# A change to a kernel

A Trainium2 kernel in Tile for eight cores. Each change is traced through the code before it is run; then its result is given, and at the end why.

## The inputs

From the reference program:

~~~python
kernel_name = 'mk_seq_preln_d1_jaxref_r8_ee266e'
~~~

The reference program's inputs, by name, type and shape, before any split over the cores:

~~~text
L0_attn_x: bfloat16 [16, 256, 256]
L0_attn_w_q_down: bfloat16 [192, 256]
L0_attn_q_norm_w: bfloat16 [192]
L0_attn_w_q_nope: bfloat16 [2048, 192]
L0_attn_w_q_rope: bfloat16 [1024, 192]
L0_attn_w_kv_down: bfloat16 [64, 256]
L0_attn_kv_norm_w: bfloat16 [64]
L0_attn_w_k_nope: bfloat16 [2048, 64]
L0_attn_w_v_up: bfloat16 [2048, 64]
L0_attn_w_k_rope: bfloat16 [64, 256]
L0_attn_w_o: bfloat16 [256, 2048]
L0_ffn_up_kernel: bfloat16 [256, 1024]
L0_ffn_up_bias: bfloat16 [1024]
L0_ffn_down_kernel: bfloat16 [1024, 256]
L0_ffn_down_bias: bfloat16 [256]
~~~

## The kernel

This version passes the check below.

~~~python
from contextlib import ExitStack
import numpy as np
import ml_dtypes
import concourse.bass as bass
import concourse.tile as tile
from concourse import mybir
from concourse.kernels.custom_comms.mesh import tile_mesh_allgather_device
from concourse.libnrt import PhysicalAddress, get_dma_mask_from_physical, logical_to_physical_core_id
ALL = ("core_a", "core_b", "hbm")
GROUPS = [list(range(8))]
F32 = mybir.dt.float32
BF = mybir.dt.bfloat16
I32 = mybir.dt.int32
U16 = mybir.dt.uint16
AF = mybir.ActivationFunctionType
OP = mybir.AluOpType
AX = mybir.AxisListType
SHIFT = 55.0
SCALE = 192.0 ** -0.5
def input_shard_spec():
    return {
        "L0_attn_x": (ALL, None, None),
        "L0_attn_w_v_up": (ALL, None),
        "L0_attn_w_o": (None, ALL),
        "L0_ffn_up_kernel": (None, ALL),
        "L0_ffn_down_kernel": (ALL, None),
    }
def _tables():
    inv = 1.0 / 10000.0 ** (np.arange(0, 64, 2, dtype=np.float32) / 64.0)
    fr = np.arange(256, dtype=np.float32)[:, None] * inv[None, :]
    cos, sin = np.cos(fr), np.sin(fr)
    q = np.stack([np.tile(cos.T, (4, 1)), np.tile(sin.T, (4, 1))], axis=1)
    k = np.stack([cos.reshape(2, 128, 32), sin.reshape(2, 128, 32)], axis=0)
    k = k.transpose(2, 1, 0, 3)
    k = np.ascontiguousarray(k).astype(np.float32).reshape(128, 128)
    first = np.concatenate([np.eye(128).astype(ml_dtypes.bfloat16).view(np.float32), k], axis=1)
    return np.ascontiguousarray(first), q.astype(ml_dtypes.bfloat16)
def kernel(tc, ins, outs):
    nc = tc.nc
    out = outs[0]
    x = ins["L0_attn_x"]
    cst_np, qtab_np = _tables()
    cst_d = nc.inline_tensor(cst_np, name="cst")
    qtab_d = nc.inline_tensor(qtab_np, name="qtab")
    with (
        tc.sbuf_pool(name="const", bufs=1) as cp,
        tc.sbuf_pool(name="work", bufs=2) as wk,
        ExitStack() as stack,
    ):
        early = ExitStack()
        banks = {}
        for name in ("o", "m0", "m1"):
            banks[name] = stack.enter_context(tc.psum_pool(name=f"ps_{name}", bufs=1))
        for name in ("s0", "s1", "s2", "s3"):
            banks[name] = early.enter_context(tc.psum_pool(name=f"ps_{name}", bufs=1))
        def C(shape, dt, name):
            return cp.tile(shape, dt, name=name)
        def bank(i, shape, dt, name):
            return banks[i].tile(shape, dt, name=name, tag="p")
        turn = [0]
        held = [None]
        def psm(shape, dt, name):
            turn[0] ^= 1
            return bank(held[0] or ("m1", "m0")[turn[0]], shape, dt, name)
        def pso(shape, dt, name):
            return bank("o", shape, dt, name)
        cst = C([128, 192], F32, "cst")
        ident = cst[:, 0:64].bitcast(BF)
        ktab = cst[:, 64:192].rearrange("p (t c d) -> p t c d", t=2, c=2)
        x_sb = C([128, 4, 256], BF, "x_sb")
        natq = C([96, 2, 256], BF, "natq")
        natk = C([128, 256], BF, "natk")
        wqp = C([128, 3104], BF, "wq")
        wq = wqp[:, 0:3072].rearrange("p (h e q) -> p h e q", h=8, e=2)
        wk_ = C([128, 8, 2, 64], BF, "wk_")
        wr = C([128, 8, 192], BF, "wr")
        qtab = C([128, 2, 256], BF, "qtab_sb")
        nw = C([128, 256], BF, "nw")
        upb = C([8, 128], BF, "upb")
        upw = C([128, 2, 128], BF, "upw")
        dnw = C([128, 256], BF, "dnw")
        wv = C([128, 2, 64], BF, "wv")
        wo = C([128, 2, 256], BF, "wo")
        dbias = C([128, 256], BF, "dbias")
        def row(name, n):
            return ins[name][:].rearrange("(a b) -> a b", a=1).broadcast_to([128, n])
        xr = x[:, :, :].rearrange("b (s p) h -> p (b s) h", p=128)
        nc.sync.dma_start(out=x_sb[:, 0:2, :], in_=xr[:, 0:2, :])
        nc.scalar.dma_start(out=cst[:], in_=cst_d[:, :])
        nc.sync.dma_start(out=natq[:], in_=ins["L0_attn_w_q_down"][:, :].rearrange("(a p) h -> p a h", p=96))
        nc.sync.dma_start(out=natk[0:64, :], in_=ins["L0_attn_w_kv_down"][:, :])
        nc.sync.dma_start(out=natk[64:128, :], in_=ins["L0_attn_w_k_rope"][:, :])
        nc.sync.dma_start(out=wr[:], in_=ins["L0_attn_w_q_rope"][:, :].rearrange("(r j) q -> r j q", j=8))
        nc.sync.dma_start(out=x_sb[:, 2:4, :], in_=xr[:, 2:4, :])
        nc.sync.dma_start(out=wq, in_=ins["L0_attn_w_q_nope"][:, :].rearrange("(h p e) q -> p h e q", p=128, e=2))
        nc.sync.dma_start(out=wk_[:], in_=ins["L0_attn_w_k_nope"][:, :].rearrange("(h p e) q -> p h e q", p=128, e=2))
        nc.gpsimd.dma_start(out=nw[:, 0:192], in_=row("L0_attn_q_norm_w", 192))
        nc.gpsimd.dma_start(out=nw[:, 192:256], in_=row("L0_attn_kv_norm_w", 64))
        nc.gpsimd.dma_start(out=dnw[:], in_=ins["L0_ffn_down_kernel"][:, :])
        nc.gpsimd.dma_start(out=upw[:], in_=ins["L0_ffn_up_kernel"][:, :].rearrange("(k p) f -> p k f", p=128))
        nc.sync.dma_start(out=qtab[:], in_=qtab_d[:, :, :])
        nc.sync.dma_start(out=wo[:], in_=ins["L0_attn_w_o"][:, :].rearrange("(k p) v -> p k v", p=128))
        nc.sync.dma_start(out=wv[:], in_=ins["L0_attn_w_v_up"][:, :].rearrange("(h v) l -> v h l", v=128))
        nc.sync.dma_start(out=upb[:], in_=ins["L0_ffn_up_bias"][:].rearrange("(a b) -> a b", a=8))
        nc.sync.dma_start(out=dbias[:], in_=row("L0_ffn_down_bias", 256))
        nshift = C([128, 1], F32, "nshift")
        eps5 = C([128, 1], F32, "eps5")
        eps6 = C([128, 1], F32, "eps6")
        nhalf = C([128, 4], F32, "nhalf")
        ones = C([128, 1], BF, "ones")
        kt_tok = C([128, 4, 129], BF, "kt_tok")
        st = C([128, 4, 6], F32, "st")
        mv = C([128, 4, 2], F32, "mv")
        rs1 = C([128, 4], F32, "rs1")
        xn = C([128, 4, 256], BF, "xn")
        xnT = C([128, 2, 512], BF, "xnT")
        cqT = C([96, 2, 512], BF, "cqT")
        Kp = C([128, 512], BF, "Kp")
        ss = C([128, 4, 2], F32, "ss")
        rr = C([128, 4, 2], F32, "rr")
        wT = C([128, 2, 320], BF, "wT")
        junk = C([128, 256], BF, "junk")
        R = C([96, 2, 2, 16, 4, 8], BF, "R")
        M = C([96, 2, 1024], BF, "M")
        vcol = C([128, 8], F32, "vcol")
        pack = C([128, 768], BF, "pack")
        pall = C([128, 8, 768], BF, "pall")
        heads, Qps, abs_, t1s, t3s = [], [], [], [], []
        for b in range(2):
            heads.append(C([128, 16, 256], BF, f"Qp{b}"))
            Qps.append(heads[b][:].rearrange("p (g h) q -> p h g q", h=4))
            abs_.append(C([128, 2, 4, 256], BF, f"ab{b}"))
            t1s.append(C([128, 4, 256], BF, f"t1{b}"))
            t3s.append(C([128, 4, 256], BF, f"t3{b}"))
        def rsqrt_cols(dst, src, n, eps):
            nc.vector.tensor_scalar(dst, src, eps, None, op0=OP.add)
            nc.gpsimd.tensor_tensor(dst, dst, nhalf[:, 0:n], op=OP.pow)
        def rsqrt_act(dst, src, n, eps):
            lt = wk.tile([128, n], F32, name="lt")
            nc.scalar.activation(lt[:], src, AF.Ln, bias=(eps5 if eps == 1e-5 else eps6)[:], scale=1.0)
            nc.scalar.activation(dst, lt[:], AF.Exp, scale=-0.5)
        def ln1_stats(b, parts=(0, 1)):
            for i in parts:
                t = 2 * b + i
                nc.vector.bn_stats(st[:, t, :], x_sb[:, t, :])
                nc.vector.bn_aggr(mv[:, t, :], st[:, t, :])
        def ln1_rsqrt(b):
            rsqrt_act(rs1[:, 2 * b:2 * b + 2], mv[:, 2 * b:2 * b + 2, 1], 2, 1e-5)
        def ln1_apply(b):
            for t in (2 * b, 2 * b + 1):
                nc.vector.tensor_scalar(xn[:, t, :], x_sb[:, t, :], mv[:, t, 0:1], rs1[:, t:t + 1], op0=OP.subtract, op1=OP.mult)
        def down_weights():
            for kk in range(2):
                p = bank(("s0", "s1")[kk], [128, 320], BF, "wTp")
                cs = slice(kk * 128, kk * 128 + 128)
                for a in range(2):
                    nc.tensor.transpose(p[:, a * 96:a * 96 + 96], natq[:, a, cs], ident[0:96, 0:96])
                nc.tensor.transpose(p[:, 192:320], natk[:, cs], ident)
                nc.scalar.copy(wT[:, kk, :], p[:])
        def x_transposed(b):
            p = bank("m0", [128, 2, 256], BF, "xnTp")
            for i in range(2):
                for kk in range(2):
                    nc.tensor.transpose(p[:, kk, i * 128:i * 128 + 128], xn[:, 2 * b + i, kk * 128:kk * 128 + 128], ident)
            nc.vector.tensor_copy(xnT[:, :, b * 256:b * 256 + 256], p[:])
        def proj_mm(b, bk):
            pr = pso([128, 2, 512], F32, "pr")
            prs = [pr[:, i, 0:256] for i in range(2)]
            pk = bank(bk, [128, 2, 64], F32, "prk")
            for i in range(2):
                t = 2 * b + i
                for kk in range(2):
                    nc.tensor.matmul(prs[i], lhsT=xnT[:, kk, t * 128:t * 128 + 128], rhs=wT[:, kk, 0:256], start=(kk == 0), stop=(kk == 1))
            for i in range(2):
                t = 2 * b + i
                for kk in range(2):
                    nc.tensor.matmul(pk[:, i, :], lhsT=xnT[:, kk, t * 128:t * 128 + 128], rhs=wT[:, kk, 256:320], start=(kk == 0), stop=(kk == 1))
            return prs, pk
        def proj_norm(b, prs):
            for i in range(2):
                t = 2 * b + i
                nc.scalar.activation(junk[:, 0:192], prs[i][:, 0:192], AF.Square, scale=192.0 ** -0.5, accum_out=ss[:, t, 0:1])
                nc.scalar.activation(junk[:, 192:256], prs[i][:, 192:256], AF.Square, scale=0.125, accum_out=ss[:, t, 1:2])
            s2 = ss[:, 2 * b:2 * b + 2, :].rearrange("p t c -> p (t c)")
            r2 = rr[:, 2 * b:2 * b + 2, :].rearrange("p t c -> p (t c)")
            rsqrt_act(r2, s2, 4, 1e-6)
        def rope_k(b, pk):
            m1 = wk.tile([128, 2, 2, 32], F32, name="m1")
            m2 = wk.tile([128, 2, 2, 32], F32, name="m2")
            for i in range(2):
                prk = pk[:, i, :].rearrange("p (a d) -> p a d", a=2)
                cosb = ktab[:, i, 0:1, :].broadcast_to([128, 2, 32])
                sinb = ktab[:, i, 1:2, :].broadcast_to([128, 2, 32])
                nc.vector.tensor_tensor(m1[:, i], prk, cosb, op=OP.mult)
                nc.vector.tensor_tensor(m2[:, i], prk, sinb, op=OP.mult)
            kk_ = kt_tok[:, 2 * b:2 * b + 2, :]
            nc.gpsimd.tensor_tensor(kk_[:, :, 0:32], m1[:, :, 0, :], m2[:, :, 1, :], op=OP.subtract)
            nc.gpsimd.tensor_tensor(kk_[:, :, 32:64], m1[:, :, 1, :], m2[:, :, 0, :], op=OP.add)
        cqs = [C([128, 192], BF, f"cq{t}") for t in range(4)]
        def latents_q(b, prs):
            for i in range(2):
                nc.vector.scalar_tensor_tensor(cqs[2 * b + i][:], prs[i][:, 0:192], rr[:, 2 * b + i, 0:1], nw[:, 0:192], op0=OP.mult, op1=OP.mult)
        def latents_qT(b, p2):
            for i in range(2):
                for c in range(2):
                    nc.tensor.transpose(p2[:, c, i * 128:i * 128 + 128], cqs[2 * b + i][:, c * 96:c * 96 + 96], ident)
            nc.vector.tensor_copy(cqT[:, :, b * 256:b * 256 + 256], p2[:])
        def latents_kv(b, prs):
            for i in range(2):
                t = 2 * b + i
                nc.vector.scalar_tensor_tensor(kt_tok[:, t, 64:128], prs[i][:, 192:256], rr[:, t, 1:2], nw[:, 192:256], op0=OP.mult, op1=OP.mult)
        def keys(b, p3):
            for i in range(2):
                nc.tensor.transpose(p3[:, i * 128:i * 128 + 128], kt_tok[:, 2 * b + i, 0:128], ident)
            nc.scalar.copy(Kp[:, b * 256:b * 256 + 256], p3[:])
        def rope_weights_mm(c, bk):
            pb = bank(bk, [96, 8, 128], BF, "pb")
            for j in range(8):
                nc.tensor.transpose(pb[:, j, :], wr[:, j, c * 96:c * 96 + 96], ident)
            return pb
        def rope_weights_out(c, a, pb, copy):
            sv = pb[:].rearrange("p j (h a d) -> p a h d j", h=16, a=2)
            copy(R[:, c, a], sv[:, a])
        def absorbed_weights(c, bk):
            pa = bk()
            for J in range(8):
                for e in range(2):
                    for h2 in range(2):
                        ps = slice(64 * h2, 64 * h2 + 64)
                        o = J * 384 + e * 192 + c * 96
                        nc.tensor.matmul(pa[h2][:, J * 64:J * 64 + 64], lhsT=wqp[ps, o:o + 128], rhs=wk_[ps, J, e, :], start=(e == 0), stop=(e == 1))
            Mv = M[:, c, :].rearrange("p (j h l) -> p j h l", j=8, h=2)
            for h2 in range(2):
                nc.scalar.copy(Mv[:, :, h2, :], pa[h2][0:96, :].rearrange("p (j l) -> p j l", j=8))
        def rope_mm(b, g, dst):
            bs = slice(b * 256, b * 256 + 256)
            for a in range(2):
                for c in range(2):
                    l = R[:, c, a, 4 * g:4 * g + 4].rearrange("p h d j -> p (h d j)")
                    nc.tensor.matmul(dst[:, a, :], lhsT=l, rhs=cqT[:, c, bs], start=(c == 0), stop=(c == 1))
            return dst
        def rope_out(b, g, dst):
            nc.scalar.copy(abs_[b][:, :, g, :], dst)
        def rope_rot(b, g2, eng=None, fast=False):
            gs = slice(2 * g2, 2 * g2 + 2)
            A, B = abs_[b][:, 0, gs, :], abs_[b][:, 1, gs, :]
            t1, t3 = t1s[b], t3s[b]
            cosb = qtab[:, 0:1, :].broadcast_to([128, 2, 256])
            sinb = qtab[:, 1:2, :].broadcast_to([128, 2, 256])
            t2 = wk.tile([128, 2, 256], BF, name="t2")
            t4 = wk.tile([128, 2, 256], BF, name="t4")
            Q = Qps[b]
            eng = eng or nc.vector
            def place(a, e, ta, tb, op):
                for h4 in range(4):
                    ps = slice(32 * h4, 32 * h4 + 32)
                    dst = Q[32 * a:32 * a + 32, h4, gs, :]
                    if h4 == 0:
                        e.tensor_tensor(ta[:, gs], ta[:, gs], tb[:], op=op)
                    (nc.gpsimd if fast and h4 % 2 else nc.sync).dma_start(out=dst, in_=ta[ps, gs])
            nc.vector.tensor_tensor(t1[:, gs], A, cosb, op=OP.mult)
            nc.vector.tensor_tensor(t2[:], B, sinb, op=OP.mult)
            place(0, nc.vector, t1, t2, OP.subtract)
            eng.tensor_tensor(t3[:, gs], B, cosb, op=OP.mult)
            eng.tensor_tensor(t4[:], A, sinb, op=OP.mult)
            place(1, eng, t3, t4, OP.add)
        def latent_mm(b, jj, dst):
            bs = slice(b * 256, b * 256 + 256)
            for j in range(2):
                J = jj * 2 + j
                for c in range(2):
                    nc.tensor.matmul(dst[:, j, :], lhsT=M[:, c, J * 128:J * 128 + 128], rhs=cqT[:, c, bs], start=(c == 0), stop=(c == 1))
            return dst
        def latent_out(b, jj, dst, copy):
            Q2 = Qps[b][:, :, jj, :].rearrange("p (j e) q -> p e j q", e=2)
            for e in range(2):
                copy(Q2[64:128, e], dst[64 * e:64 * e + 64])
        def latent_pair_out(b, p, dst, copy):
            Q2 = Qps[b][:, :, 2 * p:2 * p + 2, :].rearrange("p (j e) g q -> p e g j q", e=2)
            for e in range(2):
                copy(Q2[64:128, e], dst[64 * e:64 * e + 64])
        wt_ = C([128, 16, 32], BF, "wt_")
        wa = C([128, 16, 32], BF, "wa")
        qa = C([128, 16, 32], BF, "qa")
        hi = C([128, 512], BF, "hi")
        lo = C([128, 512], BF, "lo")
        lo2 = C([128, 512], BF, "lo2")
        g4 = C([128, 16, 32], BF, "g4")
        g5 = C([128, 4, 128], BF, "g5")
        sclb = C([128, 16], BF, "sclb")
        iscb = C([128, 16], BF, "iscb")
        g5f = g5[:].rearrange("p a b -> p (a b)").bitcast(U16)
        wtf = wt_[:].rearrange("p a b -> p (a b)").bitcast(U16)
        def quant_a():
            pq = bank("s0", [128, 4, 128], BF, "pq")
            for kk in range(2):
                nc.tensor.transpose(pq[:, 2 + kk, :], dnw[:, kk * 128:kk * 128 + 128], ident)
            for kk in range(2):
                nc.tensor.transpose(pq[:, kk, :], upw[:, kk, :], ident)
            nc.vector.tensor_copy(wt_[:].rearrange("p a b -> p (a b)"), pq[:].rearrange("p a b -> p (a b)"))
        amax = C([128, 16], F32, "amax")
        isc = C([128, 16], F32, "isc")
        p2e = C([128, 16], F32, "p2e")
        def quant_b():
            nc.vector.tensor_scalar(wa[:].rearrange("p a b -> p (a b)").bitcast(U16), wtf, 0x7FFF, None, op0=OP.bitwise_and)
            nc.vector.tensor_reduce(amax[:], wa[:], axis=AX.X, op=OP.max)
        def quant_b2():
            nc.vector.tensor_scalar(amax[:], amax[:], 1e-30, None, op0=OP.max)
            nc.vector.tensor_scalar(p2e[:].bitcast(I32), amax[:].bitcast(I32), 0x7F800000, None, op0=OP.bitwise_and)
            nc.vector.tensor_scalar(sclb[:], p2e[:], 0.25, None, op0=OP.mult)
            nc.vector.reciprocal(isc[:], sclb[:])
            nc.vector.tensor_copy(iscb[:], isc[:])
            nc.gpsimd.tensor_tensor(qa[:], wa[:], iscb[:].unsqueeze(2).broadcast_to([128, 16, 32]), op=OP.mult)
        def quant_c():
            qf = qa[:].rearrange("p a b -> p (a b)")
            nc.vector.tensor_scalar(lo[:], qf, 0.25, 0.5, op0=OP.is_ge, op1=OP.mult)
            nc.vector.tensor_scalar(lo2[:], qf, 0.75, 0.5, op0=OP.is_ge, op1=OP.mult)
            nc.vector.tensor_scalar(hi[:], qf, 1.0, None, op0=OP.max)
            nc.vector.tensor_scalar(hi[:].bitcast(U16), hi[:].bitcast(U16), 0x20, None, op0=OP.add)
            nc.vector.tensor_scalar(hi[:].bitcast(U16), hi[:].bitcast(U16), 0xFFC0, None, op0=OP.bitwise_and)
            nc.vector.tensor_scalar(hi[:], hi[:], 6.0, -1.0, op0=OP.min, op1=OP.add)
            nc.vector.tensor_scalar(g5f, wtf, 0x8000, None, op0=OP.bitwise_and)
            nc.gpsimd.tensor_tensor(lo[:], lo[:], lo2[:], op=OP.add)
            nc.gpsimd.tensor_tensor(hi[:], hi[:], lo[:], op=OP.add)
            nc.gpsimd.tensor_tensor(g4[:], hi[:].rearrange("p (a b) -> p a b", a=16), sclb[:].unsqueeze(2).broadcast_to([128, 16, 32]), op=OP.mult)
        def quant_sign():
            nc.vector.tensor_tensor(g5f, g5f, g4[:].rearrange("p a b -> p (a b)").bitcast(U16), op=OP.bitwise_or)
        def quant_d(pz):
            for kk in range(4):
                nc.tensor.transpose(pz[:, kk, :], g5[:, kk, :], ident)
            nc.vector.tensor_copy(pack[:, 0:512], pz[:].rearrange("p a b -> p (a b)"))
        woT = C([128, 2, 256], BF, "woT")
        def value_weights_a(pw):
            for h in range(2):
                for kk in range(2):
                    nc.tensor.transpose(pw[:, h, kk * 128:kk * 128 + 128], wo[:, kk, h * 128:h * 128 + 128], ident)
            nc.vector.tensor_copy(woT[:], pw[:])
        def value_weights_b(pn):
            nc.tensor.matmul(pn[0:64, :], lhsT=wv[:, 0, :], rhs=woT[:, 0, :], start=True, stop=True)
            nc.tensor.matmul(pn[64:128, :], lhsT=wv[:, 1, :], rhs=woT[:, 1, :], start=True, stop=True)
            nc.vector.tensor_copy(pack[:, 512:768], pn[:])
        def up_bias(vps):
            nc.tensor.transpose(vps[:], upb[:], ident[0:8, 0:8])
            nc.vector.tensor_copy(vcol[:], vps[:])
        warm = C([128, 512], BF, "warm")
        def keep_warm(n, bk="m1"):
            pwm = bank(bk, [128, 512], F32, "pwm")
            for _ in range(n):
                nc.tensor.matmul(pwm[:], lhsT=warm[:, 0:128], rhs=warm[:], start=True, stop=True)
        ET = mybir.EngineType
        stack.enter_context(tc.manual_schedule(engines={ET.PE, ET.Activation, ET.DVE, ET.Pool}))
        nc.scalar.preload_act_table_set("natural_log_exp_and_others")
        nc.vector.memset(warm[:], 0.0)
        nc.gpsimd.memset(ones[:], 1.0)
        nc.vector.memset(eps5[:], 1e-5)
        nc.vector.memset(eps6[:], 1e-6)
        nc.vector.memset(nshift[:], -SHIFT)
        nc.vector.memset(wqp[:, 3072:3104], 0.0)
        nc.gpsimd.memset(kt_tok[:, :, 128:129], 1.0)
        nc.gpsimd.memset(nhalf[:], -0.5)
        V = nc.vector.tensor_copy
        A = nc.scalar.copy
        HB = [128, 2, 256]
        keep_warm(5)
        ln1_stats(0)
        ln1_rsqrt(0)
        ln1_apply(0)
        down_weights()
        keep_warm(1)
        x_transposed(0)
        ln1_stats(1, (0,))
        pb0 = rope_weights_mm(0, "s2")
        prs0, pk0 = proj_mm(0, "s3")
        for a in range(2):
            rope_weights_out(0, a, pb0, V)
        ln1_stats(1, (1,))
        quant_a()
        pb1 = rope_weights_mm(1, "s1")
        proj_norm(0, prs0)
        for a in range(2):
            rope_weights_out(1, a, pb1, A)
        keep_warm(2)
        latents_q(0, prs0)
        latents_qT(0, bank("m0", [96, 2, 256], BF, "p2"))
        latents_kv(0, prs0)
        rope_k(0, pk0)
        ln1_rsqrt(1)
        r0 = rope_mm(0, 0, bank("s2", HB, F32, "pr2")[:])
        r1 = rope_mm(0, 1, bank("m1", HB, F32, "pr2")[:])
        rope_out(0, 0, r0)
        rope_out(0, 1, r1)
        def m_pair():
            t = pso([128, 2, 512], F32, "pa")
            return [t[:, 0], t[:, 1]]
        absorbed_weights(0, m_pair)
        quant_b()
        rope_rot(0, 0, fast=True)
        absorbed_weights(1, lambda: [bank(n, [128, 512], F32, "pa")[:] for n in ("s0", "s3")])
        keys(0, bank("s1", [128, 256], BF, "p3"))
        ln1_apply(1)
        value_weights_a(bank("m0", [128, 2, 256], BF, "pw"))
        r2 = rope_mm(0, 2, bank("s2", HB, F32, "pr2")[:])
        r3 = rope_mm(0, 3, bank("m1", HB, F32, "pr2")[:])
        l0 = latent_mm(0, 0, bank("s0", HB, F32, "pl")[:])
        l1 = latent_mm(0, 1, bank("s3", HB, F32, "pl")[:])
        latent_out(0, 0, l0, A)
        latent_out(0, 1, l1, A)
        rope_out(0, 2, r2)
        rope_out(0, 3, r3)
        x_transposed(1)
        quant_b2()
        prs1, pk1 = proj_mm(1, "m0")
        rope_k(1, pk1)
        rope_rot(0, 1, fast=True)
        early.close()
        ps_s_stack = ExitStack()
        ps_s = ps_s_stack.enter_context(tc.psum_pool(name="ps_s", bufs=2, reuse_waits="tile"))
        rl = C([128, 2, 4, 2, 4], F32, "rl")
        x2 = C([128, 4, 256], F32, "x2")
        xn2 = C([128, 4, 256], BF, "xn2")
        xn2T = C([128, 2, 512], BF, "xn2T")
        y = C([128, 4, 256], BF, "y")
        OT0 = C([128, 8, 256], BF, "OT0")
        OT1 = C([128, 8, 256], BF, "OT1")
        OTs = (OT0, OT1)
        Ps = {}
        Ons = {}
        def S(k, kt):
            b, g2, hp = k // 4, k % 4 // 2, k % 2
            if kt == 0:
                Ps[k] = wk.tile([128, 2, 2, 2, 256], BF, name="P", bufs=4)
            sc = ps_s.tile([128, 2, 512], F32, name="sc", tag="s")
            for i in range(2):
                nc.tensor.matmul(
                    sc[:, i, :].rearrange("p (g q) -> p g q", g=2), lhsT=Kp[:, b * 256 + kt * 128:b * 256 + kt * 128 + 128],
                    rhs=Qps[b][:, 2 * hp + i, 2 * g2:2 * g2 + 2, :],
                    start=True, stop=True,
                )
            nc.scalar.activation(Ps[k][:, kt].rearrange("p h g q -> p (h g q)"), sc[:].rearrange("p h q -> p (h q)"), AF.Exp, bias=nshift[:], scale=SCALE)
        def AV(k, alloc=None):
            b, P = k // 4, Ps[k]
            Ons[k] = wk.tile([128, 2, 4, 64], BF, name="On", bufs=3)
            o = (alloc or pso)([128, 2, 512], F32, "o")
            ov = o[:, :, 0:260].rearrange("p t (h l) -> p t h l", h=4)
            for qt in range(2):
                for gi in range(2):
                    for hi_ in range(2):
                        for kt in range(2):
                            nc.tensor.matmul(
                                ov[:, qt, 2 * gi + hi_, :], lhsT=P[:, kt, hi_, gi, qt * 128:qt * 128 + 128],
                                rhs=kt_tok[:, 2 * b + kt, 64:129], start=(kt == 0), stop=(kt == 1),
                            )
            r = rl[:, b, k % 4, :, :]
            nc.vector.reciprocal(r, ov[:, :, :, 64])
            nc.vector.tensor_tensor(Ons[k][:], ov[:, :, :, 0:64], r.unsqueeze(3).broadcast_to([128, 2, 4, 64]), op=OP.mult)
        def T(k, bk=None, copy=None):
            b, g2, hp = k // 4, k % 4 // 2, k % 2
            pt = bank(bk, [128, 2, 2, 128], BF, "pt") if bk else psm([128, 2, 2, 128], BF, "pt")
            for gi in range(2):
                for qt in range(2):
                    nc.tensor.transpose(pt[:, gi, qt, :], Ons[k][:, qt, 2 * gi:2 * gi + 2, :].rearrange("p h l -> p (h l)"), ident)
            OTv = OTs[b][:].rearrange("p (g h) q -> p g h q", h=2)
            (copy or V)(OTv[:, 2 * g2:2 * g2 + 2, hp, :], pt[:].rearrange("p j a q -> p j (a q)"))
        st2 = C([128, 4, 6], F32, "st2")
        mv2 = C([128, 4, 2], F32, "mv2")
        rs2 = C([128, 4], F32, "rs2")
        def oproj_mm(po, b, qt, J, first, last):
            nc.tensor.matmul(po, lhsT=OTs[b][:, J, qt * 128:qt * 128 + 128], rhs=pall[:, J, 512:768], start=first, stop=last)
        def residual_mm(po, b):
            for qt in range(2):
                nc.tensor.matmul(po[:, qt, :], lhsT=ident, rhs=x_sb[:, 2 * b + qt, :], start=(qt == 0), stop=False)
        def oproj_group(po, k):
            g2, hp = k % 4 // 2, k % 2
            for qt in range(2):
                for gi in range(2):
                    oproj_mm(po[:, qt, :], k // 4, qt, 4 * g2 + 2 * gi + hp, False, k % 4 == 3 and gi == 1 and qt == 1)
        def ln2_stats(b, po, rsqrt=rsqrt_cols):
            for qt in range(2):
                nc.vector.bn_stats(st2[:, 2 * b + qt, :], po[:, qt, :])
            for t in (2 * b, 2 * b + 1):
                nc.vector.bn_aggr(mv2[:, t, :], st2[:, t, :])
            rsqrt(rs2[:, 2 * b:2 * b + 2], mv2[:, 2 * b:2 * b + 2, 1], 2, 1e-5)
        def ln2_apply(b, po):
            for qt in range(2):
                t = 2 * b + qt
                nc.vector.tensor_scalar(xn2[:, t, :], po[:, qt, :], mv2[:, t, 0:1], rs2[:, t:t + 1], op0=OP.subtract, op1=OP.mult)
        def residual(b, po):
            nc.vector.tensor_tensor(x2[:, 2 * b:2 * b + 2, :], po[:], dbias[:].unsqueeze(1).broadcast_to([128, 2, 256]), op=OP.add)
        def ln2_T(b, bk):
            p = bank(bk, [128, 2, 256], BF, "xnTp2")
            for qt in range(2):
                for kk in range(2):
                    nc.tensor.transpose(p[:, kk, qt * 128:qt * 128 + 128], xn2[:, 2 * b + qt, kk * 128:kk * 128 + 128], ident)
            nc.vector.tensor_copy(xn2T[:, :, b * 256:b * 256 + 256], p[:])
        hTs = [C([128, 8, 256], BF, f"hT{b}") for b in range(2)]
        def up(b, f2, alloc):
            bs = slice(b * 256, b * 256 + 256)
            pu = alloc(HB, F32, "pu")
            for i in range(2):
                f = 2 * f2 + i
                for kk in range(2):
                    nc.tensor.matmul(pu[:, i, :], lhsT=pall[:, f, kk * 128:kk * 128 + 128], rhs=xn2T[:, kk, bs], start=(kk == 0), stop=(kk == 1))
            return pu
        def gelu(b, f2, pu):
            for i in range(2):
                f = 2 * f2 + i
                nc.scalar.activation(hTs[b][:, f, :], pu[:, i, :], AF.Gelu_apprx_tanh, bias=vcol[:, f:f + 1], scale=1.0)
        def down(b, pd, f2):
            for f in (2 * f2, 2 * f2 + 1):
                for qt in range(2):
                    nc.tensor.matmul(pd[:, qt, :], lhsT=hTs[b][:, f, qt * 128:qt * 128 + 128], rhs=pall[:, f, 256:512], start=(f == 0 and qt == 0), stop=(f == 7 and qt == 1))
        yalls = [C([128, 8, 256], BF, f"yall{t}") for t in range(4)]
        def finish(b, pd, qt):
            t = 2 * b + qt
            nc.vector.tensor_tensor(yalls[t][:, 0, :], pd[:, qt, :], x2[:, t, :], op=OP.add)
        S(0, 0)
        proj_norm(1, prs1)
        S(0, 1)
        latents_q(1, prs1)
        latents_kv(1, prs1)
        S(1, 0)
        l2 = latent_mm(0, 2, bank("m1", HB, F32, "pl")[:])
        l3 = latent_mm(0, 3, bank("m0", HB, F32, "pl")[:])
        latent_out(0, 2, l2, A)
        latent_out(0, 3, l3, A)
        latents_qT(1, pso([96, 2, 256], BF, "p2"))
        S(1, 1)
        r01 = pso([128, 2, 2, 256], F32, "pr2")
        for i in range(2):
            rope_mm(1, i, r01[:, i])
        quant_c()
        value_weights_b(bank("m0", [128, 256], F32, "pn"))
        nc.vector.tensor_copy(abs_[1][:, :, 0:2, :].rearrange("p a g q -> p g a q"), r01[:])
        S(2, 0)
        r2 = rope_mm(1, 2, bank("m1", HB, F32, "pr2")[:])
        r3 = rope_mm(1, 3, bank("m0", HB, F32, "pr2")[:])
        rope_out(1, 2, r2)
        quant_sign()
        S(2, 1)
        quant_d(pso([128, 4, 128], BF, "pz"))
        rope_out(1, 3, r3)
        rope_rot(1, 0, fast=True)
        AV(0)
        S(3, 0)
        l0 = latent_mm(1, 0, bank("m1", HB, F32, "pl")[:])
        l1 = latent_mm(1, 1, bank("m0", HB, F32, "pl")[:])
        latent_out(1, 0, l0, A)
        latent_out(1, 1, l1, A)
        tile_mesh_allgather_device(tc, pall[:], pack[:], "R p f -> S p R f", replica_groups=GROUPS)
        S(3, 1)
        keys(1, bank("m1", [128, 256], BF, "p3"))
        T(0, "m0")
        AV(1)
        rope_rot(1, 1)
        S(4, 0)
        l2 = latent_mm(1, 2, bank("m0", HB, F32, "pl")[:])
        latent_out(1, 2, l2, A)
        AV(2)
        T(1, "m1")
        S(4, 1)
        l3 = latent_mm(1, 3, bank("m0", HB, F32, "pl")[:])
        latent_out(1, 3, l3, A)
        AV(3)
        T(2, "m1")
        S(5, 0)
        up_bias(bank("m0", [128, 8], BF, "vps"))
        T(3, "m1")
        po0 = bank("m0", HB, F32, "po")
        residual_mm(po0, 0)
        S(5, 1)
        oproj_group(po0, 0)
        AV(4)
        S(6, 0)
        oproj_group(po0, 1)
        oproj_group(po0, 2)
        S(6, 1)
        T(4, "m1")
        oproj_group(po0, 3)
        AV(5)
        S(7, 0)
        ln2_stats(0, po0)
        T(5, "m1")
        S(7, 1)
        ln2_apply(0, po0)
        AV(6)
        ln2_T(0, "m1")
        AV(7, lambda shape, dt, name: ps_s.tile(shape, dt, name=name, tag="s"))
        ps_s_stack.close()
        for name in ("s0", "s1", "s2", "s3"):
            banks[name] = stack.enter_context(tc.psum_pool(name=f"ps_{name}b", bufs=1, reuse_waits="tile"))
        up_banks = (("s2", "s3", "s0", "s1"), ("s0", "s1", "s2", "s3"))
        def up_at(b, f2):
            return up(b, f2, lambda *a: bank(up_banks[b][f2], *a))
        T(6, "m1", A)
        us = [up_at(0, 0)]
        gelu(0, 0, us[0])
        po1 = pso([128, 2, 512], F32, "po")[:, 0, :].rearrange("p (t v) -> p t v", t=2)
        residual_mm(po1, 1)
        oproj_group(po1, 4)
        us += [up_at(0, 1)]
        gelu(0, 1, us[1])
        oproj_group(po1, 5)
        ok0 = C([128, 64], BF, "ok0")
        ok = C([128, 64], BF, "ok")
        okp = C([128, 1], BF, "okp")
        flag = C([1, 1], I32, "flag")
        rlf = rl[:].rearrange("p a b c d -> p (a b c d)")
        T(7, "m1")
        oproj_group(po1, 6)
        nc.gpsimd.tensor_scalar(ok0[:], rlf, 1e-36, None, op0=OP.is_ge)
        nc.vector.scalar_tensor_tensor(ok[:], rlf, 1e28, ok0[:], op0=OP.is_le, op1=OP.mult)
        nc.vector.tensor_reduce(okp[:], ok[:], axis=AX.X, op=OP.min)
        pf = bank("m1", [1, 1], F32, "pf")
        nc.tensor.matmul(pf[:], lhsT=okp[:], rhs=ones[:], start=True, stop=True)
        nc.vector.tensor_scalar(flag[:], pf[:], 127.5, None, op0=OP.is_lt)
        oproj_group(po1, 7)
        unsafe = nc.values_load(flag[0:1, 0:1], min_val=0, max_val=1, skip_runtime_bounds_check_because="a comparison's result is 0 or 1")
        with tc.If(unsafe != 0, preferred_fallthrough_block=False):
            pox = [po0, po1]
            for b in range(2):
                for qt in range(2):
                    nc.tensor.matmul(pox[b][:, qt, :], lhsT=ident, rhs=warm[:, 0:256], start=(qt == 0), stop=False)
            with tc.For_i(0, 8, 1) as J:
                for b in range(2):
                    Ox = wk.tile([128, 2, 2, 64], BF, name="Ox")
                    for e in range(2):
                        sc = bank("m1", HB, F32, "sx")
                        mx = wk.tile([128, 2], F32, name="mx")
                        dn = wk.tile([128, 2], F32, name="dn")
                        Px = wk.tile([128, 2, 256], BF, name="Px")
                        q = heads[b][:, bass.ds(J * 2 + e, 1), :].rearrange("p a q -> p (a q)")
                        for qt in range(2):
                            nc.tensor.matmul(sc[:, qt, :], lhsT=q[:, qt * 128:qt * 128 + 128], rhs=Kp[:, b * 256:b * 256 + 256], start=True, stop=True)
                        nc.vector.tensor_reduce(mx[:], sc[:], axis=AX.X, op=OP.max)
                        nc.vector.tensor_scalar(mx[:], mx[:], -SCALE, None, op0=OP.mult)
                        for qt in range(2):
                            nc.scalar.activation(Px[:, qt, :], sc[:, qt, :], AF.Exp, bias=mx[:, qt:qt + 1], scale=SCALE, accum_out=dn[:, qt:qt + 1])
                        nc.vector.reciprocal(dn[:], dn[:])
                        PxT = wk.tile([128, 2, 256], BF, name="PxT")
                        px = bank("s0", [128, 2, 256], BF, "px")
                        for qt in range(2):
                            for kt in range(2):
                                nc.tensor.transpose(px[:, kt, qt * 128:qt * 128 + 128], Px[:, qt, kt * 128:kt * 128 + 128], ident)
                        nc.vector.tensor_copy(PxT[:], px[:])
                        ox = bank("s1", [128, 2, 64], F32, "ox")
                        for qt in range(2):
                            for kt in range(2):
                                nc.tensor.matmul(ox[:, qt, :], lhsT=PxT[:, kt, qt * 128:qt * 128 + 128], rhs=kt_tok[:, 2 * b + kt, 64:128], start=(kt == 0), stop=(kt == 1))
                        nc.vector.tensor_tensor(Ox[:, :, e, :], ox[:], dn[:].unsqueeze(2).broadcast_to([128, 2, 64]), op=OP.mult)
                    OTx = wk.tile([128, 256], BF, name="OTx")
                    px = bank("s2", [128, 256], BF, "px")
                    for qt in range(2):
                        nc.tensor.transpose(px[:, qt * 128:qt * 128 + 128], Ox[:, qt].rearrange("p e l -> p (e l)"), ident)
                    nc.vector.tensor_copy(OTx[:], px[:])
                    for qt in range(2):
                        nc.tensor.matmul(pox[b][:, qt, :], lhsT=OTx[:, qt * 128:qt * 128 + 128], rhs=pall[:, bass.ds(J, 1), 512:768].rearrange("p a v -> p (a v)"), start=False, stop=False)
            for b in range(2):
                for qt in range(2):
                    nc.tensor.matmul(pox[b][:, qt, :], lhsT=ident, rhs=x_sb[:, 2 * b + qt, :], start=False, stop=(qt == 1))
            ln2_stats(0, pox[0], rsqrt_act)
            ln2_apply(0, pox[0])
            ln2_T(0, "s3")
            for f2 in range(2):
                gelu(0, f2, up_at(0, f2))
        ln2_stats(1, po1)
        ln2_apply(1, po1)
        for f2 in (2, 3):
            gelu(0, f2, up_at(0, f2))
        pd0 = bank("m1", HB, F32, "pd")
        for f2 in range(4):
            down(0, pd0, f2)
        ln2_T(1, "s3")
        us = [up_at(1, f2) for f2 in range(4)]
        for f2 in range(4):
            gelu(1, f2, us[f2])
        residual(0, po0)
        residual(1, po1)
        shared = [yl[:, 1:8] for yl in yalls]
        with tc.collective(replica_groups=GROUPS, shared_outs=shared, sems=4) as tcc:
            def collect(b, qt):
                t = 2 * b + qt
                yl = yalls[t]
                for arm in tc.SwitchCoreId([ET.Pool, ET.SP], n=128):
                    rank = arm.logical % 8
                    home = arm.logical - rank
                    def phys(r):
                        return logical_to_physical_core_id(home + r, arm.node_id_4, trn_type="TRN2")
                    root = phys(0)
                    if rank:
                        pa = PhysicalAddress.from_phys(root, node_id=arm.node_id_4)
                        tcc.remote_dma(
                            yl[:, rank], yl[:, 0], remote_sem=tcc.sems[t], pid=pa.pnc, routing_id=pa.rid,
                            dma_engine_mask=get_dma_mask_from_physical(arm.pa.phys, root),
                        )
                    else:
                        if t == 0:
                            tcc.wait_entry_barrier(synchronizes=shared)
                        total = sum(bin(get_dma_mask_from_physical(phys(r), root)).count("1") for r in range(1, 8))
                        tcc.wait_inc(tcc.sems[t], total, acquire=[yl[:, 1:8]])
                        nc.sync.dma_start(out=out[b::2, qt * 128:qt * 128 + 128, :].rearrange("r p h -> p r h"), in_=yl[:])
            for qt in range(2):
                finish(0, pd0, qt)
                collect(0, qt)
            pd1 = bank("m0", HB, F32, "pd")
            for f2 in range(4):
                down(1, pd1, f2)
            for qt in range(2):
                finish(1, pd1, qt)
                collect(1, qt)
~~~

## The check

Each version is built for the chip and then run in the instruction-level simulator with its race detector on. The run must end, and the outputs must be finite and agree with the reference within bounds. A version can fail by a data race, a semaphore race, a deadlock, NaN or inf, wrong values, a read of memory that it has not written, or a refusal by the build. The simulator fills memory that was never written with NaN and refuses most reads of bytes that still belong to an earlier tile. Tile gives a tile its slot at its first write; tiles of one tag take their slots in the order in which the code first writes them, while other ready work may be reordered; a deadlock over slots is found when the kernel is built.

## Change 1, to the kernel above

~~~diff
--- before.py
+++ after.py
@@ -540,73 +540,69 @@
         quant_d(pso([128, 4, 128], BF, "pz"))
         rope_out(1, 3, r3)
         rope_rot(1, 0, fast=True)
-        AV(0)
         S(3, 0)
         l0 = latent_mm(1, 0, bank("m1", HB, F32, "pl")[:])
+        AV(0)
         l1 = latent_mm(1, 1, bank("m0", HB, F32, "pl")[:])
         latent_out(1, 0, l0, A)
         latent_out(1, 1, l1, A)
         tile_mesh_allgather_device(tc, pall[:], pack[:], "R p f -> S p R f", replica_groups=GROUPS)
+        keys(1, bank("m1", [128, 256], BF, "p3"))
         S(3, 1)
-        keys(1, bank("m1", [128, 256], BF, "p3"))
+        S(4, 0)
         T(0, "m0")
         AV(1)
         rope_rot(1, 1)
-        S(4, 0)
         l2 = latent_mm(1, 2, bank("m0", HB, F32, "pl")[:])
         latent_out(1, 2, l2, A)
+        S(4, 1)
+        T(1, "m1")
         AV(2)
-        T(1, "m1")
-        S(4, 1)
         l3 = latent_mm(1, 3, bank("m0", HB, F32, "pl")[:])
         latent_out(1, 3, l3, A)
+        S(5, 0)
         AV(3)
         T(2, "m1")
-        S(5, 0)
+        S(5, 1)
         up_bias(bank("m0", [128, 8], BF, "vps"))
         T(3, "m1")
         po0 = bank("m0", HB, F32, "po")
         residual_mm(po0, 0)
-        S(5, 1)
         oproj_group(po0, 0)
+        S(6, 0)
         AV(4)
-        S(6, 0)
         oproj_group(po0, 1)
-        oproj_group(po0, 2)
         S(6, 1)
         T(4, "m1")
+        oproj_group(po0, 2)
+        S(7, 0)
+        AV(5)
         oproj_group(po0, 3)
-        AV(5)
-        S(7, 0)
+        S(7, 1)
         ln2_stats(0, po0)
         T(5, "m1")
-        S(7, 1)
+        AV(6)
         ln2_apply(0, po0)
-        AV(6)
-        ln2_T(0, "m1")
         AV(7, lambda shape, dt, name: ps_s.tile(shape, dt, name=name, tag="s"))
         ps_s_stack.close()
         for name in ("s0", "s1", "s2", "s3"):
             banks[name] = stack.enter_context(tc.psum_pool(name=f"ps_{name}b", bufs=1, reuse_waits="tile"))
-        up_banks = (("s2", "s3", "s0", "s1"), ("s0", "s1", "s2", "s3"))
+        up_banks = ("s0", "s1", "s3", "m1")
         def up_at(b, f2):
-            return up(b, f2, lambda *a: bank(up_banks[b][f2], *a))
-        T(6, "m1", A)
-        us = [up_at(0, 0)]
-        gelu(0, 0, us[0])
-        po1 = pso([128, 2, 512], F32, "po")[:, 0, :].rearrange("p (t v) -> p t v", t=2)
+            return up(b, f2, lambda *a: bank(up_banks[f2], *a))
+        po1 = bank("s2", HB, F32, "po")
         residual_mm(po1, 1)
         oproj_group(po1, 4)
-        us += [up_at(0, 1)]
-        gelu(0, 1, us[1])
         oproj_group(po1, 5)
+        T(6, "m1", A)
+        ln2_T(0, "s3")
+        T(7, "m1")
+        oproj_group(po1, 6)
         ok0 = C([128, 64], BF, "ok0")
         ok = C([128, 64], BF, "ok")
         okp = C([128, 1], BF, "okp")
         flag = C([1, 1], I32, "flag")
         rlf = rl[:].rearrange("p a b c d -> p (a b c d)")
-        T(7, "m1")
-        oproj_group(po1, 6)
         nc.gpsimd.tensor_scalar(ok0[:], rlf, 1e-36, None, op0=OP.is_ge)
         nc.vector.scalar_tensor_tensor(ok[:], rlf, 1e28, ok0[:], op0=OP.is_le, op1=OP.mult)
         nc.vector.tensor_reduce(okp[:], ok[:], axis=AX.X, op=OP.min)
@@ -648,7 +644,7 @@
                                 nc.tensor.matmul(ox[:, qt, :], lhsT=PxT[:, kt, qt * 128:qt * 128 + 128], rhs=kt_tok[:, 2 * b + kt, 64:128], start=(kt == 0), stop=(kt == 1))
                         nc.vector.tensor_tensor(Ox[:, :, e, :], ox[:], dn[:].unsqueeze(2).broadcast_to([128, 2, 64]), op=OP.mult)
                     OTx = wk.tile([128, 256], BF, name="OTx")
-                    px = bank("s2", [128, 256], BF, "px")
+                    px = bank("s3", [128, 256], BF, "px")
                     for qt in range(2):
                         nc.tensor.transpose(px[:, qt * 128:qt * 128 + 128], Ox[:, qt].rearrange("p e l -> p (e l)"), ident)
                     nc.vector.tensor_copy(OTx[:], px[:])
@@ -660,20 +656,19 @@
             ln2_stats(0, pox[0], rsqrt_act)
             ln2_apply(0, pox[0])
             ln2_T(0, "s3")
-            for f2 in range(2):
-                gelu(0, f2, up_at(0, f2))
         ln2_stats(1, po1)
         ln2_apply(1, po1)
-        for f2 in (2, 3):
+        for f2 in range(4):
             gelu(0, f2, up_at(0, f2))
-        pd0 = bank("m1", HB, F32, "pd")
+        pd0 = pso([128, 2, 512], F32, "pd")[:, 0, :].rearrange("p (t v) -> p t v", t=2)
+        for f2 in range(2):
+            down(0, pd0, f2)
+        residual(0, po0)
+        ln2_T(1, "m0")
         for f2 in range(4):
+            gelu(1, f2, up_at(1, f2))
+        for f2 in range(2, 4):
             down(0, pd0, f2)
-        ln2_T(1, "s3")
-        us = [up_at(1, f2) for f2 in range(4)]
-        for f2 in range(4):
-            gelu(1, f2, us[f2])
-        residual(0, po0)
         residual(1, po1)
         shared = [yl[:, 1:8] for yl in yalls]
         with tc.collective(replica_groups=GROUPS, shared_outs=shared, sems=4) as tcc:
~~~

### Trace

1. Hunks in order.
 - Hunk A1: `AV(0)` moves behind `S(3, 0)` and `l0`. `keys(1)` moves ahead of `S(3, 1)`, and `S(4,·)` to `S(7,·)` move earlier against the AV, T and oproj calls. Touched: tags P (4 slots), On (3 slots) and s (2 slots); banks o, m0, m1.
 - Hunk A2: after `ps_s_stack.close()`, `up_banks` becomes one tuple s0, s1, s3, m1. `po1` moves from o to s2, `ln2_T(0)` from m1 to s3, and the two early `up`/`gelu` pairs go.
 - Hunk B: in the If, the outer `px` moves from s2 to s3.
 - Hunk C: the If's two gelu calls go. All four `gelu(0)` follow the If. `pd0` moves to o, `residual(0)` comes earlier, `ln2_T(1)` moves to m0, and `down(0)` is split in two halves.

2. P slots. `manual_schedule` names PE, Activation, DVE and Pool, so the trace treats the written order as each one's queue order. `S(k,0)` makes `Ps[k]`, whose first write is the Exp. With `bufs=4`, P4 needs P0 free, and `AV(0)` is written before `S(4, 0)`. P5 needs `AV(1)`, which precedes `S(5, 0)`. P6 needs `AV(2)`, before `S(6, 0)`. P7 needs `AV(3)`, before `S(7, 0)`. Each releasing PE read stands ahead of the scores whose Exp waits for it, so no cycle.

3. On slots, `bufs=3`. On3 needs T(0): `T(0, "m0")` precedes `AV(3)`. On4 needs T(1), written before `AV(2)`. On5 needs T(2), written after `AV(3)` and before `AV(5)`. On6 needs T(3), after `AV(3)` and before `AV(4)`. On7 needs T(4), after `S(6, 1)` and before `AV(7)`. Each T also follows its own AV: T(1) after `AV(1)`, T(5) after `AV(5)`, T(6) and T(7) after `AV(7)`.

4. Does a score now read a query or key that is not yet written? `S(4,·)` takes `Qps[1][:, 0:2, 0:2, :]` and `S(5,·)` takes heads 2:4 of the same g 0:2. Their rotary rows 0..63 come from `rope_rot(1, 0)`; rows 64..127 come from `latent_out(1, 0, ...)` and `latent_out(1, 1, ...)`, where jj is the g index. All stand earlier. `S(6, 0)` needs g 2:4: `rope_rot(1, 1)`, `latent_out(1, 2)` and `latent_out(1, 3)` all precede `S(5, 0)`. Kp columns 256:512 come from `keys(1)`, now before `S(3, 1)`. Its sources in `kt_tok` for t=2,3 come from `rope_k(1, pk1)` and `latents_kv(1, prs1)`, well before.

5. Could the moved `rope_rot(1, 1)` cross `S(4, 0)`? Its DMAs write g 2:4 of `Qp1` while the scores read g 0:2. The bytes differ; a coarser tracker would only add a wait on a matmul already queued. Closed.

6. Banks around the allgather.
 - m1: r2, l0 (read by `latent_out(1, 0, l0, A)`), keys' p3, T(1).
 - m0: r3, l1, T(0), l2, l3, vps, po0.
 - o: pz, then AV(0), AV(1) and so on.
 - The Activation order is latent_out(1,0), latent_out(1,1), keys copy, Exp of S(3,1), Exp of S(4,0). The PE order is AV(0) between l0 and l1, keys' transposes, S(3,1), S(4,0). AV(0) waits for the DVE copy of pz, and that waits only for earlier PE transposes. `l1` waits for `rope_out(1, 3, r3)`, which precedes it. No wait points forward.

7. DVE against PE near the tail. DVE: AV(5) reads, `ln2_stats(0, po0)`, T(5) copy, AV(6) reads, `ln2_apply(0)`, AV(7) reads, ln2_T(0) copy, T(7) copy. PE: AV(5), oproj 3, S(7,1), T(5), AV(6), AV(7), po1 matmuls, T(6), ln2_T(0), T(7). Both lists name shared items in the same order. The group for po0 runs 0, 1, 2, 3; OT0 is filled by T(3) before the first, and stop falls on k=3.

8. Score slots: sixteen `sc` tiles take slots 0,1,0,1..., and AV(7)'s tile is the seventeenth, after S(7,0). S(7,1) keeps the other slot until its Exp. The pools s0..s3 then open over this space with `reuse_waits="tile"`. Does po1's first matmul into s2 overtake a reader? If s2 lies under S(7,1)'s tile, its reader is that Exp; AV(7) on the PE already had to wait for the Exp's output P7. If s2 lies under AV(7)'s tile, the DVE reads must be waited for; that is the builder's tile wait, the same mechanism s2's earlier first tile used. Which half is not printed, but neither breaks the printed dependencies.

9. `po1 = bank("s2", HB, F32, "po")`: 2*256*4 = 2048 bytes, exactly one bank. `residual_mm` has start only at qt=0. The Trainium skill's PSUM page says the first-matmul flag clears a whole bank's bits, so qt=1 overwrites once and then accumulates. No other group uses s2 while po1 lives: `px` left it for s3, and the up tuple omits it. oproj 4 and 5 read OT1 filled by T(4) and T(5), 6 follows T(6), and 7 follows T(7).

10. The If. Live across it are po0 in m0 and po1 in s2. It uses m1, s0, s1 and s3. pf in m1 is read by the `flag` line before; s3's `xnTp2` is copied before. Fresh start at qt=0 rebuilds both accumulators, the loop adds eight J, and x closes. `ln2_T(0, "s3")` rewrites xn2T's first half. Dropping its gelu is safe because no gelu(0) has run yet: all four ups read xn2T after the If on either path.

11. After the If. up(0,0..3) go to s0, s1, s3, m1; gelu frees each. `pd0` is a two-bank tile in o of which `[:, 0, :]` is 512 fp32, one bank; o's last user was AV(6), read by DVE. `down(0)` starts at f=0, qt=0 and stops at f=7, qt=1; the work between its halves writes m0, s0, s1, s3 and m1, so no start clears its bits.

12. Could `ln2_T(1, "m0")` deadlock on po0? The last reader of po0 is `residual(0, po0)`, now written directly before it. DVE reaches it after `ln2_apply(1, po1)`, none of which waits for later PE work. The transposes then get xn2 t=2,3 from that apply. up(1,0..3) reuse the four banks after gelu(0,0..3); down(0,2) and down(0,3) follow. PE waits for Activation only on gelus whose ups precede, so no cycle.

13. End: `residual(1, po1)` fills x2 t=2,3; `finish(0, pd0, qt)` uses x2 t=0,1 from the earlier residual. `pd1` takes m0 after xnTp2's copy. The old two-dimensional `up_banks` has no remaining user, and `us` is not read again. SBUF allocations are unchanged.

14. Weighing: no slot order, start flag or producer is broken. The riskiest new access is the m0 transpose of `ln2_T(1, "m0")` over po0, closed by `residual(0, po0)` standing just ahead; next is po1 in s2 through the If, closed by `px = bank("s3", ...)`. What remains is the unseen pool-reuse machinery. The forecast is a pass.

Verdict before the run: it passes the check (chance of passing: 88 in 100).

### Result

The version passed the check.

## Why change 1 passed

A near version deadlocked:

~~~text
concourse.bass_interp.DeadlockException: Deadlock detected!
Tile px_1105 (needed by I-1106, InstMatmult from kernel.py::649) is waiting for a slot of tag 'p' of pool 'ps_s2b' (bufs=1); all of that tag's slots are held by po_984.
If the tiles on a line above must be live at the same time, raise bufs= for their tag or give some of them another tag.
Core 0, ins I-1107, InstMatmult from kernel.py::649 deadlocked waiting for instruction I-1106, InstMatmult from kernel.py::649 to start in instruction I-1107
Core 0, ins I-1108, InstTensorCopy from kernel.py::650 deadlocked waiting for instruction I-1107, InstMatmult from kernel.py::649 to complete in instruction I-1108
[cut]
~~~

From that version to this one:

~~~diff
--- before.py
+++ after.py
@@ -645,5 +645,5 @@
                         nc.vector.tensor_tensor(Ox[:, :, e, :], ox[:], dn[:].unsqueeze(2).broadcast_to([128, 2, 64]), op=OP.mult)
                     OTx = wk.tile([128, 256], BF, name="OTx")
-                    px = bank("s2", [128, 256], BF, "px")
+                    px = bank("s3", [128, 256], BF, "px")
                     for qt in range(2):
                         nc.tensor.transpose(px[:, qt * 128:qt * 128 + 128], Ox[:, qt].rearrange("p e l -> p (e l)"), ident)
~~~

The easiest place to break was the new home of `po1`. `po1 = bank("s2", HB, F32, "po")` takes the only slot of tag `p` in `ps_s2b` and stays live across the If: the loop still accumulates into `pox[b]`, and `ln2_stats(1, po1)` and `residual(1, po1)` read it afterwards.

In the near version the loop's outer tile was still `px = bank("s2", [128, 256], BF, "px")`. The message says that px_1105, needed by I-1106, waits for a slot of pool `ps_s2b` (bufs=1) held by po_984. The code allows only `po1` as that holder. Its release needs the readers after the If, and the transposes into `px` come before them, so the wait closes on itself. The rule comes from the code and the message: one slot per bank pool, freed only after the tile's last access. Tile finds this deadlock while building, so no program reaches a chip.

`px = bank("s3", [128, 256], BF, "px")` removes it. The earlier user of `s3`, the tile of `ln2_T(0, "s3")`, has been copied to `xn2T` before the If. The loop's other tiles use `m1`, `s0` and `s1`, the If's own `ln2_T(0, "s3")` takes `s3` again after the loop, and `po0` holds `m0`. The rewritten `up_banks` also leaves out `s2`, and `residual(0, po0)` frees `m0` before `ln2_T(1, "m0")`.

The trace in hindsight. The forecast was right. Step 10 decided it: it lists `po0` in `m0` and `po1` in `s2` as live across the If, with only `m1`, `s0`, `s1` and `s3` used inside. Step 9 had noted that `px` left `s2` for `s3`, and step 14 named that line as the guard. The near run confirms it.

The recount agrees: sixteen `sc` tiles with AV(7)'s as the seventeenth, 2048 bytes for `po1`, and the slot orders of steps 2 and 3.

Step 8 rested on the placement of the reopened pools, which is not printed, and on `reuse_waits="tile"`. The result settles that doubt for the simulator; a chip run is not run.

To carry over. When a long-lived accumulator moves to another single-slot PSUM pool, list every tile allocated from that pool between its first write and its last read, inside rarely taken If and loop bodies too.
